# Full-width stationary operand for the count and mix-sum matmuls of the gather path, with the matching row offset in the stores that read the sums

A Trainium2 kernel in raw Bass, reviewed for correctness before it was run.

## The reference

~~~python
import numpy as np
import jax
import jax.numpy as jnp
def _softmax(x, axis=-1):
    return jax.nn.softmax(x, axis=axis)
def _gelu(x):
    return jax.nn.gelu(x, approximate=True)
def _silu(x):
    return jax.nn.silu(x)
def _sigmoid(x):
    return jax.nn.sigmoid(x)
def _layernorm(x, axis=-1, eps=1e-05):
    m = jnp.mean(x, axis=axis, keepdims=True)
    v = jnp.var(x, axis=axis, keepdims=True)
    return (x - m) / jnp.sqrt(v + eps)
def _scatter_add(tgt, idx, src, axis=0):
    return tgt.at[idx].add(src)
def _segment_sum(src, seg, n):
    return jax.ops.segment_sum(src, seg, n)
kernel_name = 'mk_gnn_preln_d1_gnn_r8_da53ee'
def setup_inputs(seed: int=0):
    np.random.seed(seed)
    _w = jnp.asarray
    def _rec_inputs():
        import jax
        import jax.numpy as jnp
        _gk = jax.random.key(seed)
        x = -0.000202 + 1 * jax.random.normal(jax.random.fold_in(_gk, 1), (6250, 128), jnp.float32)
        src = jax.random.randint(jax.random.fold_in(_gk, 2), (200000,), 0, 6250, jnp.int32)
        dst = jnp.minimum((6250 * jax.random.uniform(jax.random.fold_in(_gk, 3), (200000,)) ** 2.0).astype(jnp.int32), 49999)
        _o = jnp.argsort(dst, stable=True)
        src = src[_o]
        dst = dst[_o]
        return (x, src, dst)
    x, src, dst = _rec_inputs()
    def _L0_gnn_setup():
        import jax, jax.numpy as jnp
        import numpy as np
        N_NODES = 6250
        N_EDGES = 50000
        IN_DIM = 128
        HIDDEN = 128
        OUT_DIM = 128
        MIX = 4
        def _gelu(x):
            return jax.nn.gelu(x, approximate=False)
        key = jax.random.key(seed)
        ks = jax.random.split(key, 8)
        X = jax.random.normal(ks[0], (N_NODES, IN_DIM), dtype=jnp.float32)
        edge_index = jax.random.randint(ks[1], (2, N_EDGES), 0, N_NODES, dtype=jnp.int64)
        s = lambda fan_in: 1.0 / np.sqrt(fan_in)
        W1 = jax.random.uniform(ks[2], (HIDDEN, IN_DIM), jnp.float32, -s(IN_DIM), s(IN_DIM))
        b1 = jax.random.uniform(ks[3], (HIDDEN,), jnp.float32, -s(IN_DIM), s(IN_DIM))
        WA = jax.random.uniform(ks[4], (HIDDEN, HIDDEN), jnp.float32, -s(HIDDEN), s(HIDDEN))
        WB = jax.random.uniform(ks[5], (MIX, HIDDEN), jnp.float32, -s(HIDDEN), s(HIDDEN))
        W2 = jax.random.uniform(ks[6], (OUT_DIM, 2 * HIDDEN), jnp.float32, -s(2 * HIDDEN), s(2 * HIDDEN))
        b2 = jax.random.uniform(ks[7], (OUT_DIM,), jnp.float32, -s(2 * HIDDEN), s(2 * HIDDEN))
        return {'X': X, 'edge_index': edge_index, 'W1': W1, 'b1': b1, 'WA': WA, 'WB': WB, 'W2': W2, 'b2': b2}
    _L0_gnn_all = _L0_gnn_setup()
    _L0_gnn_in = {k: v for k, v in _L0_gnn_all.items() if k in ('W1', 'b1', 'WA', 'WB', 'W2', 'b2')}
    del _L0_gnn_all
    return {'x': x, 'src': src, 'dst': dst, 'L0_gnn_W1': _L0_gnn_in['W1'], 'L0_gnn_b1': _L0_gnn_in['b1'], 'L0_gnn_WA': _L0_gnn_in['WA'], 'L0_gnn_WB': _L0_gnn_in['WB'], 'L0_gnn_W2': _L0_gnn_in['W2'], 'L0_gnn_b2': _L0_gnn_in['b2']}
def reference(x, src, dst, L0_gnn_W1, L0_gnn_b1, L0_gnn_WA, L0_gnn_WB, L0_gnn_W2, L0_gnn_b2):
    import jax
    import jax.numpy as jnp
    def _L0_gnn_ref(X, edge_index, W1, b1, WA, WB, W2, b2):
        import jax, jax.numpy as jnp
        import numpy as np
        N_NODES = 6250
        N_EDGES = 50000
        IN_DIM = 128
        HIDDEN = 128
        OUT_DIM = 128
        MIX = 4
        def _gelu(x):
            return jax.nn.gelu(x, approximate=False)
        num_nodes = X.shape[0]
        H = _gelu(X @ W1.T + b1)
        src, dst = (edge_index[0], edge_index[1])
        X_src = H[src]
        W_tar = _gelu(X_src @ WA.T) @ WB.T
        cross = X_src[:, :, None] * W_tar[:, None, :]
        agg = jax.ops.segment_sum(cross, dst, num_segments=num_nodes)
        agg = _gelu(agg)
        out_edge = jnp.einsum('ehm,em->eh', agg[dst], W_tar)
        ones = jnp.ones((src.shape[0],), X.dtype)
        cnt = jax.ops.segment_sum(ones, dst, num_segments=num_nodes)
        agg_node = jax.ops.segment_sum(out_edge, dst, num_segments=num_nodes)
        agg_node = agg_node / jnp.maximum(cnt, 1.0)[:, None]
        feat = _gelu(jnp.concatenate([agg_node, H], axis=1))
        out = feat @ W2.T + b2
        return out
    edge_index = jnp.stack([src, dst])
    h = jnp.maximum(_layernorm(x, axis=-1), 0.0)
    x = x + _L0_gnn_ref(h, edge_index, L0_gnn_W1, L0_gnn_b1, L0_gnn_WA, L0_gnn_WB, L0_gnn_W2, L0_gnn_b2)
    return x
_drawn_inputs = setup_inputs
def setup_inputs(seed=0):
    import zlib
    import numpy as np
    out = dict(_drawn_inputs(seed))
    spreads = {}
    factors = {'L0_gnn_b1': 6.811, 'L0_gnn_WA': 8.0, 'L0_gnn_WB': 8.0}
    for name, (base, spread) in spreads.items():
        noise = np.random.default_rng([zlib.crc32(name.encode()), seed]).standard_normal(out[name].shape)
        drawn = base * np.exp(spread * noise) if base else spread * noise
        out[name] = jnp.asarray(drawn.astype(out[name].dtype))
    for name, factor in factors.items():
        out[name] = (out[name] * factor).astype(out[name].dtype)
    return out
~~~

## The kernel before

This version passed the check below.

Parts that the change does not touch are left out, as marked.

~~~python
import concourse.bass as bass
from concourse import mybir
from contextlib import ExitStack
P = 128
N = 6250
E = 200000
D = 128
MIX = 4
PL = MIX + 1
SPL = 3
NT = -(-N // P)
NCH = -(-NT // 4)
EARLY = 10
AHEAD = 6
CBUFS = 3
NN = NT * P
ET = 1568
GP = 112
GC = ET // GP
PAD_DST = 1 << 20
EPS = 1e-5
RSQRT_BITS = 0x5F3759DF
EDGE = [0, 100, 400, 698, 996, 1294, 1536]
K = len(EDGE) - 1
WIDE = [EDGE[k + 1] - EDGE[k] for k in range(K)]
FROM = [0, 191, 388, 516, 617, 705]
TO = [204, 404, 528, 630, 717, 781]
GSZ = [6, 3, 2, 2, 2, 1]
CWS = [10, 10, 10, 10, 10, 8]
CW = max(CWS)
S = K - 1
LOWEST = EDGE[2]
PITCH = [max(WIDE[2::2]), LOWEST]
SW = max(WIDE[2:])
GROUPS = [(TO[k] - FROM[k]) // GSZ[k] for k in range(K)]
ORDER = list(range(K - 1, -1, -1))
TILE0 = {k: sum(TO[j] - FROM[j] for j in ORDER[:ORDER.index(k)]) for k in ORDER}
GROUP0 = {k: sum(GROUPS[j] for j in ORDER[:ORDER.index(k)]) for k in ORDER}
CTT = sum(TO[k] - FROM[k] for k in range(K))
CGG = sum(GROUPS)
EXACT = 256
GUARD = 8192.0
D0 = EDGE[K]
DT = D0 // P
G0 = 768
G1 = 1564
G = 2
W = 24
TG = G1 - G0
NG = TG // G
NA = N - D0 + W
R = 10
ROW = 140
TP = 2 * (D + MIX)
NP = 1 + SPL * MIX
SLOT = PL * W
EV = MIX + 2
EV_LAST = 2 * MIX
EV_BANK = [2, 4, 5, 6]
MB = 4
EB = 6
HA = 6
HB = 4
LEAD = 16
CROW = LEAD + SPL * MIX * D
CB = 4
AB = 7
NAB = NT // AB
WROWS = MIX * SPL
PRE = 30
GATHERS = [36, 68, 76, 76, 76, 66]
LOW_GROUPS = [0, 14, 13, 7, 0, 0]
assert sum(GATHERS) == NG and len(GATHERS) == S + 1 and DT * P == D0
assert sum(LOW_GROUPS) == GROUPS[0] and len(LOW_GROUPS) == S + 1
GPS = 4
U = GPS * G
STEPS = ET // U
NGG = ET // G
PASSES = -(-N // W)
NACC = N + W
MS = 3
class Count:
    def __init__(self, chunk, index, number, first):
        self.chunk = chunk
        self.index = index
        self.number = number
        self.first = first
        self.size = GSZ[chunk]
        self.key = TILE0[chunk] + GSZ[chunk] * index
class Slot:
    def __init__(self, stage, at, unit, gathers, counts):
        self.stage = stage
        self.at = at
        self.unit = unit
        self.gathers = gathers
        self.counts = counts
def share(n, q, slots):
    return range(n * q // slots, n * (q + 1) // slots) if 0 <= q < slots else range(0)
def weave(a, b):
    at = [((i + 0.5) / len(part), n, x) for n, part in enumerate((a, b)) for i, x in enumerate(part)]
    return [x for _, _, x in sorted(at)]
def schedule():
    out, g0, low, tile, number = [], 0, 0, 0, 0
    for stage in range(S + 1):
        slots = NT if stage else PRE
        k = K - 1 - stage
        mine = [(k, j) for j in range(GROUPS[k])] if k >= 1 else []
        mine = weave(mine, [(0, j) for j in range(low, low + LOW_GROUPS[stage])])
        low += LOW_GROUPS[stage]
        counts = []
        for c, j in mine:
            counts.append(Count(c, j, number, tile))
            number += 1
            tile += GSZ[c]
        first, last = (2, NT - 3) if stage else (0, PRE)
        until = NT - 6 if stage == S else slots
        for q in range(slots):
            out.append(Slot(stage, q, q if stage else None,
                            [g0 + g for g in share(GATHERS[stage], q, until)],
                            [counts[i] for i in share(len(counts), q - first, last - first)]))
        g0 += GATHERS[stage]
    return out
SLOTS = schedule()
KEYS = [c.key + t for slot in SLOTS for c in slot.counts for t in range(c.size)]
BUILT = [sum(len(slot.counts) for slot in SLOTS if slot.stage < s) for s in range(S + 1)]
# ... lines 126 to 135 left out
def gnn_kernel(nc, x, src_e, dst_e, dst_g, w1t, b1, wat, wbt, w2t, b2, out):
# ... lines 137 to 141 left out
    ALU = mybir.AluOpType
    ACT = mybir.ActivationFunctionType
    AX = mybir.AxisListType
    ctx = ExitStack()
    with ctx:
        def sb(name, shape, dt=f32):
            return ctx.enter_context(nc.sbuf_tensor(name, shape, dt))
        def sem(name):
            return ctx.enter_context(nc.semaphore(name))
        def dram(name, shape, dt=f32):
            return nc.dram_tensor(name, shape, dt, kind="Internal").ap()
        table = dram("node_table", [NN, ROW])
        parts = dram("product_parts", [P, NT, CROW], bf16)
        own = dram("own_part", [P, NT, D])
        dense_d = dram("dense_columns", [P, MIX, D0])
        rest_d = dram("gathered_columns", [P, PL, NA])
        sums_d = dram("mix_sums", [NP, NN])
        weights_d = dram("mix_weights", [WROWS, NN], bf16)
        bounds = dram("tile_bounds", [2, ET], i32)
        most_d = dram("largest_counts", [P])
        HALF = NT * PITCH[0] // 2
# ... lines 163 to 166 left out
        counts = [at(b * HALF, NT * PITCH[b] // 2).bitcast(bf16).rearrange("p (a n) -> p a n", n=PITCH[b]) for b in (0, 1)]
        acc = at(ACC0, PL * NA).rearrange("p (m n) -> p m n", m=PL)
        dn = at(0, MIX * D0).rearrange("p (m n) -> p m n", m=MIX)
        assert MIX * D0 <= HALF and NT * D <= ACC0 - HALF
        QW = 3104 + R * ROW + CTT + -(-CTT // 2) + HA * NT * CW // 2 + MIX * SW
        q = sb("q", [P, QW])
        cbuf = q[:, 0:CB * CROW // 2].bitcast(bf16).rearrange("p (b x) -> p b x", b=CB)
        RING0 = CB * CROW // 2
        ring = q[:, RING0:RING0 + R * ROW].rearrange("p (s d) -> p s d", d=ROW)
        ring_b = q[:, RING0:RING0 + R * ROW].bitcast(bf16).rearrange("p (s d) -> p s d", d=2 * ROW)
        KEY0 = RING0 + R * ROW
        nkey_b = q[:, KEY0:KEY0 + CTT]
        KA_WORDS = -(-CTT // 2)
# ... lines 180 to 183 left out
        stage = q[:, STAGE0:STAGE0 + MIX * SW].rearrange("p (m n) -> p m n", m=MIX)
        sstage = sb("sstage", [NP, LOWEST])
        src_g = sb("src_g", [P, TG], i32)
        dloc_g = sb("dloc_g", [P, TG], bf16)
# ... lines 188 to 228 left out
        TAIL = [CBUFS * 4 * MIX * D, CBUFS * 4 * CROW // 2, 2 * 4 * ROW, 32, GC * P]
# ... lines 230 to 239 left out
        EARLY_ZERO = [ACC0, TAIL0 - 2 * GC]
        LAST = range(NCH - CBUFS, NCH)
        ZEROED = 3 + 2 * CBUFS
# ... lines 243 to 255 left out
        FR = max(CGG, NG)
        frow = [big[0:1, MIX * D0 + FR * i:MIX * D0 + FR * (i + 1)] for i in range(2)]
        assert MIX * D0 + 2 * FR <= HALF
        acc_g = at(0, PL * NACC).rearrange("p (m n) -> p m n", m=PL)
        GEN0 = PL * NACC
        src_a = at(GEN0, ET).bitcast(i32)
# ... lines 262 to 269 left out
        x_own = at(HALF, NT * D).rearrange("p (a d) -> p a d", d=D)
        weights = q[0:WROWS, 0:NN // 2].bitcast(bf16)
        sums_n = q[:, NN // 2:NN // 2 + NP * NT].rearrange("p (m a) -> p m a", m=NP)
        assert NN // 2 + NP * NT <= KEY0
        res = q[:, KEY0:KEY0 + 8 * D].rearrange("p (b a d) -> p b a d", b=2, a=4)
        fa = [q[:, KEY0 + 8 * D + 4 * P * i:KEY0 + 8 * D + 4 * P * (i + 1)] for i in (0, 1)]
# ... lines 276 to 286 left out
        ps = ctx.enter_context(nc.psum_tensor("ps", [P, 8, 512], f32))
        XQ = [0, 4, 16, 32, NT]
        XP = len(XQ) - 1
# ... lines 290 to 364 left out
        general_gelu = sem("general_gelu")
        general_stored = sem("general_stored")
        general_loaded = sem("general_loaded")
        chosen = sem("chosen")
        ga_ready = sem("ga_ready")
        sums_stored = sem("sums_stored")
        sums_loaded = sem("sums_loaded")
        weights_ready = sem("weights_ready")
# ... lines 373 to 382 left out
        GBANKS = (0, 7, 1)
        def group_psum(g, c0, c1):
            first = SLOT * (g % 2)
            return ps[:, GBANKS[g // 2 % 2], first + c0:first + c1]
        block = ctx.enter_context(nc.Block())
# ... lines 388 to 393 left out
        ETILES = [(a, min(a + 4, DT)) for a in range(0, DT, 4)] + [(a, min(a + 4, NT)) for a in range(DT, NT, 4)]
        NE = len(ETILES)
        NDENSE = -(-DT // 4)
        def agg(c, m0, m1):
            a0, a1 = ETILES[c]
            if c < NDENSE:
                return dn[:, m0:m1, P * a0:P * a1]
            return acc[:, m0:m1, P * a0 - D0:P * a1 - D0]
        def general_path(eng, step):
            eng.wait_ge(general_ready, 1)
# ... lines 404 to 417 left out
        def _(sp):
# ... lines 419 to 426 left out
            for i in range(2, XP):
                sp.dma_start(x_sb[:, XQ[i]:XQ[i + 1], :], x[:, XQ[i]:XQ[i + 1], :]).then_inc(ld_x[i], 16)
            sp.dma_start(dst_r, dst_e).then_inc(ld_edges, 16)
            sp.dma_start(src_r, src_e[:, 0:TO[K - 1]]).then_inc(ld_edges, 16)
            sp.dma_start(src_g[:, :], src_e[:, G0:G1]).then_inc(ld_src_g, 16)
            sp.wait_ge(bounds_ready, 2)
            sp.dma_start(bounds[0, :].rearrange("(p c) -> p c", c=GC), gmin).then_inc(st_bounds, 16)
            sp.dma_start(bounds[1, :].rearrange("(p c) -> p c", c=GC), gmax).then_inc(st_bounds, 16)
            sp.wait_ge(st_bounds, 32)
            sp.dma_start(tmin_b, bounds[0:1, :].to_broadcast([P, ET])).then_inc(ld_base, 16)
            for c in range(NCH + 3):
                if c < NCH:
                    k = len(tiles(c))
                    sp.wait_ge(h_copied, c + 1)
                    sp.wait_ge(t_copied, c + 1)
                    sp.wait_ge(t_split, c + 1)
                    sp.dma_start(table[cols(c), :].rearrange("(a p) d -> p a d", p=P),
                                 row[:, c % 2, 0:k, :]).then_inc(row_stored[c % 2], 16)
                    sp.wait_ge(own_added, c + 1)
                    sp.dma_start(own[:, 4 * c:4 * c + k, :], x_sb[:, 4 * c:4 * c + k, :]).then_inc(own_stored, 16)
                if c >= 3:
                    b = c - 3
                    k = len(tiles(b))
                    sp.wait_ge(part_lo, b + 1)
                    sp.wait_ge(t_in_parts, b + 1)
                    sp.dma_start(parts[:, 4 * b:4 * b + k, :], c3[:, b % CBUFS, 0:k, :])\
                        .then_inc(parts_stored[b % CBUFS], 16)
            sp.wait_ge(keys_ready, 1)
            for u in range(S * NT):
                s, a = 1 + u // NT, u % NT
                if s == 1 and a % 4 == 0:
                    c = a // 4
                    sp.wait_ge(parts_stored[c % CBUFS], 16 * (c // CBUFS + 1))
                if u >= CB:
                    sp.wait_ge(unit_done, u - CB + 1)
                sp.dma_start(cbuf[:, u % CB, :], parts[:, a, :]).then_inc(cbuf_loaded[u % CB], 16)
                if s >= 2 and a == 4:
                    k = K + 1 - s
                    sp.wait_ge(evacuated, EV * (s - 1))
                    sp.dma_start(dense_d[:, :, EDGE[k]:EDGE[k + 1]], stage[:, :, 0:WIDE[k]]).then_inc(dense_stored, 16)
                    sp.dma_start(sums_d[:, EDGE[k]:EDGE[k + 1]], sstage[:, 0:WIDE[k]]).then_inc(dense_stored, 16)
                if s == S and a == 18:
                    sp.wait_ge(counted, CTT)
                    sp.wait_ge(hot_b_ready, -(-CTT // HB))
                    sp.dma_start(tmin_r, bounds[0:1, :]).then_inc(rows_loaded, 16)
                    sp.dma_start(tmax_r, bounds[1:2, :]).then_inc(rows_loaded, 16)
                    sp.wait_ge(most_ready, NAB + 1)
                    sp.dma_start(most_d.rearrange("(p a) -> p a", a=1), most_p[:, NAB:NAB + 1]).then_inc(most_stored, 16)
                if s == S and a == 24:
                    sp.wait_ge(most_stored, 16)
                    sp.dma_start(most_r, most_d.rearrange("(a p) -> a p", a=1)).then_inc(most_loaded, 16)
                if s == S and a >= 8 and (a - 8) % 6 == 0 and (a - 8) // 6 < S - 1:
                    k = K - 1 - (a - 8) // 6
                    if a == 8:
                        sp.wait_ge(dense_stored, 32 * (S - 1))
                    sp.dma_start(dn[:, :, EDGE[k]:EDGE[k + 1]], dense_d[:, :, EDGE[k]:EDGE[k + 1]]).then_inc(dn_loaded, 16)
            sp.wait_ge(evacuated, EV * (S - 1) + EV_LAST)
            sp.dma_start(sums_d[:, 0:LOWEST], sstage[:, 0:LOWEST]).then_inc(dense_stored, 16)
            with sp.If(flagged(sp) >= 1):
                sp.wait_ge(unit_done, S * NT)
                sp.wait_ge(added, NG)
                sp.wait_ge(dn_loaded, 16 * (S - 1))
                sp.wait_ge(dense_stored, 32 * (S - 1) + 16)
                sp.dma_start(src_a, src_e).then_inc(ld_general, 16)
                sp.dma_start(dloc_a.bitcast(i32), dst_e).then_inc(ld_general, 16)
                sp.dma_start(tmin_a, bounds[0:1, :].to_broadcast([P, ET])).then_inc(ld_general, 16)
                sp.dma_start(tmax_a, bounds[1:2, :]).then_inc(ld_general, 16)
                sp.wait_ge(general_gelu, MIX)
                sp.dma_start(dense_d, acc_g[:, 0:MIX, 0:D0]).then_inc(general_stored, 16)
                sp.dma_start(rest_d, acc_g[:, :, D0:NACC]).then_inc(general_stored, 16)
                sp.dma_start(sums_d[:, 0:D0], acc_g[0:NP, MIX, 0:D0]).then_inc(general_stored, 16)
                sp.wait_ge(general_stored, 48)
                sp.dma_start(dn, dense_d).then_inc(general_loaded, 16)
                sp.dma_start(acc, rest_d).then_inc(general_loaded, 16)
                sp.wait_ge(general_loaded, 32)
            sp.wait_ge(edges_done, 1)
            sp.wait_ge(dn_loaded, 16 * (S - 1))
            sp.wait_ge(dense_stored, 32 * (S - 1) + 16)
            sp.dma_start(sums_d[:, D0:NN], acc[0:NP, MIX, 0:NN - D0]).then_inc(sums_stored, 16)
            sp.sem_inc(edges_done, 1)
            sp.wait_ge(sums_stored, 16)
            sp.dma_start(sums_n, sums_d.rearrange("r (p a) -> p r a", a=NT)).then_inc(sums_loaded, 16)
            sp.wait_ge(unit_done, S * NT)
            sp.wait_ge(own_stored, 16 * NCH)
            for i in range(4):
                a = slice(16 * i, min(16 * i + 16, NT))
                sp.dma_start(x_own[:, a, :], own[:, a, :]).then_inc(own_loaded[i], 16)
            sp.dma_start(w2a_sb, w2t[:, 0, :]).then_inc(ld_w2a, 16)
            sp.wait_ge(weights_ready, 1)
            sp.dma_start(weights_d.rearrange("r (p a) -> p r a", a=NT),
                         parts_n.rearrange("p m s a -> p (m s) a")).then_inc(weights_stored, 16)
            sp.wait_ge(weights_stored, 16)
            sp.dma_start(weights, weights_d).then_inc(weights_loaded, 16)
            for c in range(NE):
                a0, a1 = ETILES[c]
                sp.wait_ge(res_ready, c + 1)
                sp.dma_start(out[:, a0:a1, :], res[:, c % 2, 0:a1 - a0, :]).then_inc(res_stored[c % 2], 16)
            sp.wait_ge(res_stored[0], 16 * ((NE + 1) // 2))
            sp.wait_ge(res_stored[1], 16 * (NE // 2))
        @block.gpsimd
        def _(pool):
            pool.memset(ident, 0.0).then_inc(consts, 1)
            pool.iota(iota[:, :], [[1, W]], base=0, channel_multiplier=0,
                      allow_small_or_imprecise_dtypes=True).then_inc(consts, 1)
            pool.iota(iota_a[:, :], [[1, NT * CW]], base=0, channel_multiplier=0,
                      allow_small_or_imprecise_dtypes=True).then_inc(consts, 1)
            pool.iota(iota_b[:, :], [[1, P]], base=0, channel_multiplier=0,
                      allow_small_or_imprecise_dtypes=True).then_inc(consts, 1)
            pool.wait_ge(consts, 4)
            pool.affine_select(out=ident, in_=ident, compare_op=ALU.not_equal, fill=1.0,
                               base=0, pattern=[[-1, P]], channel_multiplier=1).then_inc(consts, 1)
            pool.memset(ones[:, :], 1.0).then_inc(consts, 1)
            pool.memset(zero[:, :], 0.0).then_inc(consts, 1)
            for k in range(K + 1):
                pool.memset(edge_t[:, k:k + 1], float(EDGE[k])).then_inc(smalls, 1)
            for k in range(K):
                pool.memset(edge_t[:, K + 2 + k:K + 3 + k], float(EDGE[k + 1] - CWS[k])).then_inc(smalls, 1)
            pool.memset(edge_t[:, K + 1:K + 2], float(RSQRT_BITS)).then_inc(smalls, 1)
            pool.memset(shifts[:, 0:1], 1).then_inc(smalls, 1)
            pool.memset(shifts[:, 1:2], P.bit_length() - 1).then_inc(smalls, 1)
            pool.memset(row_b[:, :, :, TP:2 * ROW], 0.0).then_inc(row_set, 1)
            pool.memset(c3[:, :, :, 0:LEAD], 0.0).then_inc(row_set, 1)
            pool.wait_ge(row_set, 2)
            pool.memset(row_b[:, :, :, TP:TP + 1], 1.0).then_inc(row_set, 1)
            pool.memset(big[:, EARLY_ZERO[0]:EARLY_ZERO[1]], 0.0).then_inc(early_zeroed, 1)
            pool.wait_ge(ld_b2, 16)
            pool.wait_ge(row_set, 3)
            for c in range(NCH + 4):
                if c < NCH:
                    k = len(tiles(c))
                    pool.wait_ge(z_ready, c + 1)
                    pool.tensor_tensor(x_sb[:, 4 * c:4 * c + k, :], x_sb[:, 4 * c:4 * c + k, :],
                                       b2_sb[:, None, :].to_broadcast([P, k, D]), ALU.add).then_inc(b2_added, 1)
                if c >= 4:
                    b = c - 4
                    k = len(tiles(b))
                    t = row[:, b % 2, 0:k, D:D + MIX]
                    rest = left[:, 0, 0:MIX * k].rearrange("p (a m) -> p a m", m=MIX)
                    def part(s):
                        return row_b[:, b % 2, 0:k, TP + 1 + MIX * s:TP + 1 + MIX * (s + 1)]
                    pool.wait_ge(t_copied, b + 1)
                    if b >= 2:
                        pool.wait_ge(t_in_parts, b - 1)
                    pool.tensor_copy(part(0), t).then_inc(t_high, 1)
                    pool.wait_ge(t_high, b + 1)
                    pool.wait_ge(t_split, b)
                    pool.tensor_tensor(rest, t, part(0), ALU.subtract).then_inc(t_left, 1)
                    pool.wait_ge(t_left, b + 1)
                    pool.tensor_copy(part(1), rest).then_inc(t_mid, 1)
# ... lines 576 to 621 left out
        def _(act):
            def normalise(c):
# ... lines 624 to 626 left out
                for j, a in enumerate(tiles(c)):
                    last = nc.scalar.activation(z[c % 2][:, j, :], x_sb[:, a, :], ACT.Identity,
                                                scale=rstd[:, a:a + 1], bias=mv[:, a, 0:1])
                last.then_inc(z_ready, 1)
            def clear(b, a0, a1, c0=0):
                rows = at(b * HALF + a0 * PITCH[b] // 2, (a1 - a0) * PITCH[b] // 2)
# ... lines 633 to 710 left out
            def hot_batch(b):
# ... lines 712 to 714 left out
                for i in range(n):
                    t = KEYS[HB * b + i]
                    last = nc.scalar.activation(hot_b[:, b % 2, i, :], iota_b[:, :], ACT.Abs, bias=nkey_b[:, t:t + 1])
                last.then_inc(off_ready, 1)
                act.wait_ge(off_ready, b + 1)
                nc.scalar.activation(hot_b[:, b % 2, 0:n, :], hot_b[:, b % 2, 0:n, :], ACT.Relu,
                                     bias=ones[:, :], scale=-1.0).then_inc(hot_b_ready, 1)
            def evacuate(b, to):
                n = moving(b)[1] - moving(b)[0]
                for m in range(MIX):
                    nc.scalar.activation(to[:, m, 0:n], ps[:, 3 + m, 0:n], ACT.Gelu).then_inc(evacuated, 1)
                    for _, c0, c1 in sum_columns(b)[m:m + 1]:
                        nc.scalar.activation(sstage[:, c0:c1], ps[0:NP, 3 + m, n:n + c1 - c0],
                                             ACT.Copy).then_inc(evacuated, 1)
            first_slot = {}
# ... lines 730 to 761 left out
            with act.If(flagged(act) >= 1):
# ... lines 763 to 770 left out
                for m in range(MIX):
                    nc.scalar.activation(acc_g[:, m, 0:D0], acc_g[:, m, 0:D0], ACT.Gelu).then_inc(general_gelu, 1)
            act.wait_ge(edges_done, 2)
            ahead = AHEAD
# ... lines 775 to 795 left out
        def _(v):
# ... lines 797 to 861 left out
            def gather_keys():
                link(nc.vector.tensor_reduce(low_g, tmin_b[:, G0:G1].rearrange("p (j t) -> p j t", t=G),
                                             axis=AX.X, op=ALU.min))
                chained()
                link(nc.vector.tensor_scalar_max(low_g, low_g, float(D0)))
                chained()
                link(nc.vector.tensor_tensor(dloc_g[:, :].rearrange("p (j t) -> p j t", t=G),
                                             dst_r[:, G0:G1].rearrange("p (j t) -> p j t", t=G),
                                             low_g[:, :, None].to_broadcast([P, NG, G]), ALU.subtract))
                link(nc.vector.tensor_scalar_add(base_g[:, :], low_g[0:1, :], -float(D0)))
            v.wait_ge(smalls, 2 * K + 4)
            moments(0, 4)
# ... lines 874 to 876 left out
            for c in range(NCH + 6):
# ... lines 878 to 924 left out
                if 5 <= c < NCH + 5:
# ... lines 926 to 928 left out
                    v.wait_ge(t_split, b + 1)
                    nc.vector.tensor_copy(c3[:, b % CBUFS, 0:k, 0:NP],
                                          row_b[:, b % 2, 0:k, TP:TP + NP]).then_inc(t_in_parts, 1)
                    nc.vector.tensor_tensor(cf[:, b % CBUFS, 0:k, :, :], cf[:, b % CBUFS, 0:k, :, :],
                                            c3[:, b % CBUFS, 0:k, LEAD:LEAD + MIX * D]
# ... lines 934 to 961 left out
            def add_group(g):
# ... lines 963 to 965 left out
                else:
                    v.wait_ge(added, g)
                to = acc[:, :, bass.ds(starts_g.pop(g), W)]
                nc.vector.tensor_tensor(to, to, group_psum(g, 0, SLOT)
                                        .rearrange("p (m w) -> p m w", w=W), ALU.add).then_inc(added, 1)
            def add_counts(c):
# ... lines 972 to 990 left out
            def check_bounds():
# ... lines 992 to 1016 left out
                chained()
                link(nc.vector.tensor_scalar_max(lg, lg, float(D0)))
                chained()
                link(nc.vector.tensor_tensor(hg, hg, lg, ALU.subtract))
# ... lines 1021 to 1034 left out
            for slot in SLOTS:
# ... lines 1036 to 1050 left out
                for g in slot.gathers:
                    starts_g[g] = column(regs_g[g % 6], base_g[:, g:g + 1], N - D0)
                    if g % 2 == 1 and g + 1 < NG:
                        make_eq(g + 1)
# ... lines 1055 to 1081 left out
            with v.If(flagged(v) >= 1):
# ... lines 1083 to 1103 left out
                with v.Fori(0, PASSES) as w:
                    with v.If(widest >= w * W):
                        with v.Fori(0, STEPS) as i:
# ... lines 1107 to 1109 left out
                            def add(j):
                                v.wait_ge(group_summed, GPS * n + NG + j + 1)
                                v.wait_ge(added, GPS * n + NG + j)
                                to = acc_g[:, :, bass.ds(starts[j], W)]
                                nc.vector.tensor_tensor(to, to, ps[:, GBANKS[j % MS], 0:SLOT]
                                                        .rearrange("p (m w) -> p m w", w=W), ALU.add)\
                                    .then_inc(added, 1)
# ... lines 1117 to 1159 left out
            for c in range(NE + 1):
# ... lines 1161 to 1166 left out
                        v.wait_ge(spread, t + 1)
                        pair = agg(c, 2 * h, 2 * h + 2)
                        nc.vector.tensor_tensor(pair, pair, ps[:, 2 * (t % 3):2 * (t % 3) + 2, 0:k], ALU.mult)\
                            .then_inc(prod_ready, 1)
                if c >= 1:
                    v.wait_ge(pair_ready, c)
                    nc.vector.tensor_tensor(agg(c - 1, 0, 1), agg(c - 1, 0, 1), agg(c - 1, 1, 2),
                                            ALU.add).then_inc(node_ready, 1)
        @block.tensor
        def _(pe):
            pe.wait_ge(consts, 7)
            pe.wait_ge(ld_w, 80)
            for c in range(NCH + 3):
                if c < NCH:
                    pe.wait_ge(z_ready, c + 1)
                    if c >= 2:
                        pe.wait_ge(hn_ready, c - 1)
                    for j in range(len(tiles(c))):
                        last = nc.tensor.transpose(ps[:, c % 2, P * j:P * j + P], z[c % 2][:, j, :], ident)
                    last.then_inc(zt_ready, 1)
                if 1 <= c < NCH + 1:
                    b = c - 1
                    k = P * len(tiles(b))
                    pe.wait_ge(hn_ready, b + 1)
                    if b >= 1:
                        pe.wait_ge(ht_ready, b)
                    nc.tensor.matmul(ps[:, 2, 0:k], w1_sb, hn[b % 2][:, 0:k], start=True, stop=True)\
                        .then_inc(h_ready, 1)
                if 2 <= c < NCH + 2:
                    b = c - 2
                    k = P * len(tiles(b))
                    pe.wait_ge(ht_ready, b + 1)
                    if b >= 1:
                        pe.wait_ge(gu_ready, b)
                    nc.tensor.matmul(ps[:, 3, 0:k], wa_sb, ht[b % 3][:, 0:k], start=True, stop=True)\
                        .then_inc(u_ready, 1)
                if c >= 3:
                    b = c - 3
                    k = len(tiles(b))
                    if b >= 2:
                        pe.wait_ge(h_copied, b - 1)
                    pe.wait_ge(gu_ready, b + 1)
                    for j in range(k):
                        nc.tensor.transpose(ps[:, 4 + b % 2, P * j:P * j + P], ht[b % 3][:, P * j:P * j + P], ident)
                    if b > 0:
                        pe.wait_ge(t_copied, b)
                    for j in range(k):
                        last = nc.tensor.matmul(ps[:, 6, MIX * j:MIX * j + MIX], gu[b % 2][:, P * j:P * j + P],
                                                wb_sb[:, :], start=True, stop=True)
                    last.then_inc(rows_ready, 1)
                    if b > 0:
                        pe.wait_ge(own_added, b)
                    pe.wait_ge(gh_ready, b + 1)
                    for j in range(k):
                        last = nc.tensor.matmul(ps[:, 7, P * j:P * j + P], gh[b % 2][:, P * j:P * j + P], w2b_sb,
                                                start=True, stop=True)
                    last.then_inc(own_ready, 1)
            pe.wait_ge(hn_ready, NCH)
            pe.wait_ge(ht_ready, NCH)
            pe.wait_ge(gu_ready, NCH)
            pe.wait_ge(h_copied, NCH)
            pe.wait_ge(t_copied, NCH)
            pe.wait_ge(own_added, NCH)
            for g in range(4):
                nc.tensor.matmul(group_psum(g, 0, SLOT), zero[:, :], zero[:, 0:SLOT], start=True, stop=True)
            def sum_group(o, b, e, s):
                for t in range(G):
                    nc.tensor.matmul(o[:, 0:MIX * W], ring[:, s + t, 0:D], mask[:, b, t, :, :],
                                     start=(t == 0), stop=(t == G - 1))
                for t in range(G):
                    last = nc.tensor.matmul(o[0:NP, MIX * W:SLOT], ring_b[:, s + t, TP:TP + NP],
                                            eq[:, e, t, :], start=(t == 0), stop=(t == G - 1))
                last.then_inc(group_summed, 1)
            def fill(bank):
                nc.tensor.matmul(ps[:, 3 + bank, :], zero[:, :], zero[:, None, :].to_broadcast([P, 4, P]),
                                 start=True, stop=True)
            for slot in SLOTS:
                s = slot.stage
                if s == 0:
                    fill(0)
                for g in slot.gathers:
                    pe.wait_ge(masks_ready, g + 1)
                    if g >= 4 and g % 2 == 0:
                        pe.wait_ge(added, g - 2)
                    sum_group(group_psum(g, 0, SLOT), g % MB, g % EB, G * g % R)
                for c in slot.counts:
                    n = NT * CWS[c.chunk]
                    if c.number >= 2:
                        pe.wait_ge(counts_added, c.number - 1)
                    for t in range(c.size):
                        ct = c.first + t
                        pe.wait_ge(hot_a_ready, ct + 1)
                        pe.wait_ge(hot_b_ready, ct // HB + 1)
                        nc.tensor.matmul(ps[:, 1 + c.number % 2, 0:n], hot_b[:, ct // HB % 2, ct % HB, :],
                                         hot_a[:, ct % HA, 0:n], start=(t == 0), stop=(t == c.size - 1))\
                            .then_inc(counted, 1)
                    if s == 0:
                        fill(1 + c.number % 2)
                if s >= 1:
                    k, a = K - s, slot.unit
                    u = NT * (s - 1) + a
                    c0, c1 = moving(k)
                    n = c1 - c0
                    sums = {m: (d0, d1) for m, d0, d1 in sum_columns(k)}
                    c = cbuf[:, u % CB, :]
                    pe.wait_ge(cbuf_loaded[u % CB], 16 * (u // CB + 1))
                    if a == 0:
                        pe.wait_ge(counts_added, BUILT[s])
                    for m in range(MIX):
                        if a == 0 and s >= 2:
                            pe.wait_ge(evacuated, EV * (s - 2) + EV_BANK[m])
                        for part in range(SPL):
                            last = nc.tensor.matmul(ps[:, 3 + m, 0:n], c[:, LEAD + P * (MIX * part + m):LEAD + P * (MIX * part + m + 1)],
                                                    counts[k % 2][:, a, c0:c1], start=(a == 0 and part == 0),
                                                    stop=(a == NT - 1 and part == SPL - 1))
                            if m in sums and part == 0:
                                d0, d1 = sums[m]
                                nc.tensor.matmul(ps[:, 3 + m, n:n + d1 - d0], c[:, 0:P],
                                                 counts[k % 2][:, a, c0 + d0:c0 + d1], start=False, stop=False)
                    last.then_inc(unit_done, 1)
            with pe.If(flagged(pe) >= 1):
                def step(i, n):
                    for j in range(GPS):
                        pe.wait_ge(masks_ready, GPS * n + NG + j + 1)
                        sum_group(ps[:, GBANKS[j % MS], 0:SLOT], j % MS, j % MS, G * j)
                general_path(pe, step)
            pe.wait_ge(weights_loaded, 16)
            pe.wait_ge(ld_w2a, 16)
            pe.wait_ge(chosen, 5)
            pe.wait_ge(edges_done, 2)
            for c in range(NE + 2):
                if c < NE:
                    a0, a1 = ETILES[c]
                    for h in range(2):
                        t = 2 * c + h
                        if t >= 3:
                            pe.wait_ge(prod_ready, t - 2)
                        for b in range(2):
                            last = nc.tensor.matmul(ps[:, 2 * (t % 3) + b, 0:P * (a1 - a0)], choose[:, 2 * h + b, :],
                                                    weights[:, P * a0:P * a1], start=True, stop=True)
                        last.then_inc(spread, 1)
                if c >= 2:
                    b = c - 2
# ... lines 1310 to 1312 left out
                    if b >= 2:
                        pe.wait_ge(res_ready, b - 1)
                    nc.tensor.matmul(ps[:, 6 + b % 2, 0:P * (a1 - a0)], unit,
                                     x_own[:, a0:a1, :].rearrange("p a d -> p (a d)"), start=True, stop=False)
                    pe.wait_ge(fa_ready, b + 1)
                    for j in range(a1 - a0):
                        last = nc.tensor.matmul(ps[:, 6 + b % 2, P * j:P * j + P], fa[b % 2][:, P * j:P * j + P],
                                                w2a_sb, start=False, stop=(j == a1 - a0 - 1))
                    last.then_inc(out_ready, 1)
_OUT = "out_dram"
def kernel(x, src, dst, L0_gnn_W1, L0_gnn_b1, L0_gnn_WA, L0_gnn_WB, L0_gnn_W2, L0_gnn_b2):
# ... lines 1324 to 1346 left out
    for name, a in laid_out.items():
        arrays[f"in_{name}"] = a = _np.ascontiguousarray(a)
        args.append(nc.dram_tensor(f"in_{name}", a.shape, _mybir.dt.from_np(a.dtype), kind="ExternalInput").ap())
    out = nc.dram_tensor(_OUT, (P, NT, D), _mybir.dt.float32, kind="ExternalOutput").ap()
# ... lines 1351 to 1354 left out
~~~

## The change

The gather path sums thirteen bf16 columns per edge (a one and three parts of each of the four mix weights) with a stationary operand only 13 columns wide. The change widens it to the last 128 bf16 columns of the gathered row, so that every weight load is a full 128-column non-fp32 load, the shape that takes the fast weight load. The thirteen useful sums then land in PSUM and accumulator partitions 112 to 124, and the two stores to `sums_d` read them there. The other output rows are not used for the final values.

~~~diff
--- before.py
+++ after.py
@@ -51,8 +51,10 @@
 NA = N - D0 + W
 R = 10
 ROW = 140
 TP = 2 * (D + MIX)
+TS = 2 * ROW - P
+SR = TP - TS
 NP = 1 + SPL * MIX
 SLOT = PL * W
 EV = MIX + 2
 EV_LAST = 2 * MIX
@@ -493,17 +495,17 @@
                 sp.dma_start(tmax_a, bounds[1:2, :]).then_inc(ld_general, 16)
                 sp.wait_ge(general_gelu, MIX)
                 sp.dma_start(dense_d, acc_g[:, 0:MIX, 0:D0]).then_inc(general_stored, 16)
                 sp.dma_start(rest_d, acc_g[:, :, D0:NACC]).then_inc(general_stored, 16)
-                sp.dma_start(sums_d[:, 0:D0], acc_g[0:NP, MIX, 0:D0]).then_inc(general_stored, 16)
+                sp.dma_start(sums_d[:, 0:D0], acc_g[SR:SR + NP, MIX, 0:D0]).then_inc(general_stored, 16)
                 sp.wait_ge(general_stored, 48)
                 sp.dma_start(dn, dense_d).then_inc(general_loaded, 16)
                 sp.dma_start(acc, rest_d).then_inc(general_loaded, 16)
                 sp.wait_ge(general_loaded, 32)
             sp.wait_ge(edges_done, 1)
             sp.wait_ge(dn_loaded, 16 * (S - 1))
             sp.wait_ge(dense_stored, 32 * (S - 1) + 16)
-            sp.dma_start(sums_d[:, D0:NN], acc[0:NP, MIX, 0:NN - D0]).then_inc(sums_stored, 16)
+            sp.dma_start(sums_d[:, D0:NN], acc[SR:SR + NP, MIX, 0:NN - D0]).then_inc(sums_stored, 16)
             sp.sem_inc(edges_done, 1)
             sp.wait_ge(sums_stored, 16)
             sp.dma_start(sums_n, sums_d.rearrange("r (p a) -> p r a", a=NT)).then_inc(sums_loaded, 16)
             sp.wait_ge(unit_done, S * NT)
@@ -1233,9 +1235,9 @@
                 for t in range(G):
                     nc.tensor.matmul(o[:, 0:MIX * W], ring[:, s + t, 0:D], mask[:, b, t, :, :],
                                      start=(t == 0), stop=(t == G - 1))
                 for t in range(G):
-                    last = nc.tensor.matmul(o[0:NP, MIX * W:SLOT], ring_b[:, s + t, TP:TP + NP],
+                    last = nc.tensor.matmul(o[:, MIX * W:SLOT], ring_b[:, s + t, TS:TS + P],
                                             eq[:, e, t, :], start=(t == 0), stop=(t == G - 1))
                 last.then_inc(group_summed, 1)
             def fill(bank):
                 nc.tensor.matmul(ps[:, 3 + bank, :], zero[:, :], zero[:, None, :].to_broadcast([P, 4, P]),
~~~

## The check

The check is the build for the chip, then a run in the instruction-level simulator with its race detector on. The run must end, and the outputs must be finite and agree with the reference within bounds. The ways it can end:

A. it passes
B. a data race: two accesses to the same memory (SBUF, PSUM or DRAM) that nothing orders, a PSUM bank conflict among them
C. a semaphore race: a wait that different increments can meet, or an increment or clear that is not ordered with a wait and can change what the wait sees
D. deadlock or hang: instructions wait on each other for ever, whether the build finds the cycle, the simulator stops, or the run times out
E. NaN or inf turns up in an output or on the way
F. wrong values: finite, but they differ from the reference by more than the check allows
G. a read of memory that was never written or still holds another tile's data, or an access out of bounds
H. the build refuses the kernel: no space, an operand or instruction that the hardware rules do not allow, or a check of the builder such as low-precision accumulation
I. the chip stops the program with an error

## The review, before the run

**Indices.** `ROW = 140` gives 280 bf16 columns. `TP = 264`, `TS = 280 - 128 = 152`, `SR = 112`, and `SR + NP = 125`, which is within 128. Stationary column 112 is bf16 column 264, the 1.0, and columns 113 to 124 are the twelve parts. Columns 125 to 127 are the zeros from `pool.memset(row_b[:, :, :, TP:2 * ROW], 0.0)`. Both stores to `sums_d` that read plane `MIX` moved to `acc[SR:SR + NP, MIX, ...]` and `acc_g[SR:SR + NP, MIX, ...]`. The column count `NN - D0 = 4736` fits in `NA = 4738`.

**Ordering.** `ring` is already read over `0:D` by the fp32 matmuls of the same group, behind `masks_ready`. `group_summed` still rides on the last matmul. The reuse wait `pe.wait_ge(added, g - 2)` is unchanged. The `MIX * W` matmuls already write all four quadrants of the bank, so the wider output opens no new bank conflict. Increment counts are the same as before.

**PSUM bits.** The Trainium skill's PSUM page says a starting matmul clears bits, not data, over its bank and quadrants. The widened start now clears all four quadrants instead of the first. The 96 columns of this group are complete by then, and the neighbouring slot has no open accumulation. This is safe.

**Builder rules.** The operand has 128 stationary columns in bf16 and 24 output columns inside one bank, at partition 0. A DMA starting at partition 112 raises no visible problem. The skill's tensor-engine page asks for a full 128-column non-fp32 weight for the fast load, and this matches.

**Contents of the widened operand.** This place deserves the least trust. Bf16 columns 152 to 263 are not bf16 data. They are the halves of the fp32 words `ring[:, s, 76:132]`: 52 columns of H and the four fp32 mix weights. The odd positions are high halves and hold sane truncated values. The 56 even positions are low mantissa halves, whose bits are close to random.

A low half has an all-ones bf16 exponent about once in 256, which makes it NaN or, rarely, infinite. One group has 2 × 128 rows, so 256 × 56 / 256 gives about 56 such values. There are 398 groups, so the first group meets them almost surely. H and the weights are kept at fp32 precision: the dense path splits its products into `SPL = 3` parts to preserve it.

The moving operand `eq` cannot mask them, because 0 × NaN is NaN. One bad entry in stationary column m makes output row m NaN in all 24 columns. Many even rows below 112 of `o[:, MIX * W:SLOT]` therefore turn NaN. `add_group` then reads all 128 partitions of `group_psum(g, 0, SLOT)` and adds them into `acc[:, :, ...]`, so NaN also enters SBUF plane `MIX`.

The old form wrote only `o[0:NP, ...]`. The other rows kept the zeros of the starting `zero` matmuls, so the same full-width add was finite. The dense path's wide operand `c[:, 0:P]` is different: its extra columns are genuine bf16 product parts.

**Does the NaN reach the output?** Output rows of a matmul are independent, so rows 112 to 124 remain exact. The visible consumers of `agg` use planes 0 to 3, and the two changed stores to `sums_d` take only rows 112 to 124. The final values should be right if nothing objects to non-finite intermediates. A simulator that checks the results of instructions stops at the first group's sum matmul, or at the `add_group` that reads it. No line clears or skips the garbage rows.

**Other suspicions.** A hidden reader of `acc[0:NP, MIX]` would give wrong values; none is visible. The general path is behind `flagged(...) >= 1` and carries the same hazard and the same offset. All 140 words of a gathered row are stored to `table`, so the extra columns are not unwritten memory.

Chances: A 24%, B 1%, C 1%, D 1%, E 68%, F 2%, G 1%, H 1%, I 1%.

Forecast: E

## The result

The version produced NaN or inf.

~~~text
NonfiniteError: q has 32 nan elements, 0.1953125%
~~~

## The repair

A later version passed the same check. Against the failing version:

~~~diff
--- before.py
+++ after.py
@@ -46,20 +46,18 @@
 G1 = 1564
 G = 2
 W = 24
 TG = G1 - G0
 NG = TG // G
 NA = N - D0 + W
 R = 10
 ROW = 140
 TP = 2 * (D + MIX)
-TS = 2 * ROW - P
-SR = TP - TS
 NP = 1 + SPL * MIX
 SLOT = PL * W
 EV = MIX + 2
 EV_LAST = 2 * MIX
 EV_BANK = [2, 4, 5, 6]
 MB = 4
 EB = 6
 HA = 6
 HB = 4
@@ -490,27 +488,27 @@
                 sp.wait_ge(dn_loaded, 16 * (S - 1))
                 sp.wait_ge(dense_stored, 32 * (S - 1) + 16)
                 sp.dma_start(src_a, src_e).then_inc(ld_general, 16)
                 sp.dma_start(dloc_a.bitcast(i32), dst_e).then_inc(ld_general, 16)
                 sp.dma_start(tmin_a, bounds[0:1, :].to_broadcast([P, ET])).then_inc(ld_general, 16)
                 sp.dma_start(tmax_a, bounds[1:2, :]).then_inc(ld_general, 16)
                 sp.wait_ge(general_gelu, MIX)
                 sp.dma_start(dense_d, acc_g[:, 0:MIX, 0:D0]).then_inc(general_stored, 16)
                 sp.dma_start(rest_d, acc_g[:, :, D0:NACC]).then_inc(general_stored, 16)
-                sp.dma_start(sums_d[:, 0:D0], acc_g[SR:SR + NP, MIX, 0:D0]).then_inc(general_stored, 16)
+                sp.dma_start(sums_d[:, 0:D0], acc_g[0:NP, MIX, 0:D0]).then_inc(general_stored, 16)
                 sp.wait_ge(general_stored, 48)
                 sp.dma_start(dn, dense_d).then_inc(general_loaded, 16)
                 sp.dma_start(acc, rest_d).then_inc(general_loaded, 16)
                 sp.wait_ge(general_loaded, 32)
             sp.wait_ge(edges_done, 1)
             sp.wait_ge(dn_loaded, 16 * (S - 1))
             sp.wait_ge(dense_stored, 32 * (S - 1) + 16)
-            sp.dma_start(sums_d[:, D0:NN], acc[SR:SR + NP, MIX, 0:NN - D0]).then_inc(sums_stored, 16)
+            sp.dma_start(sums_d[:, D0:NN], acc[0:NP, MIX, 0:NN - D0]).then_inc(sums_stored, 16)
             sp.sem_inc(edges_done, 1)
             sp.wait_ge(sums_stored, 16)
             sp.dma_start(sums_n, sums_d.rearrange("r (p a) -> p r a", a=NT)).then_inc(sums_loaded, 16)
             sp.wait_ge(unit_done, S * NT)
             sp.wait_ge(own_stored, 16 * NCH)
             for i in range(4):
                 a = slice(16 * i, min(16 * i + 16, NT))
                 sp.dma_start(x_own[:, a, :], own[:, a, :]).then_inc(own_loaded[i], 16)
             sp.dma_start(w2a_sb, w2t[:, 0, :]).then_inc(ld_w2a, 16)
@@ -1225,38 +1223,41 @@
                     last.then_inc(own_ready, 1)
             pe.wait_ge(hn_ready, NCH)
             pe.wait_ge(ht_ready, NCH)
             pe.wait_ge(gu_ready, NCH)
             pe.wait_ge(h_copied, NCH)
             pe.wait_ge(t_copied, NCH)
             pe.wait_ge(own_added, NCH)
             for g in range(4):
                 nc.tensor.matmul(group_psum(g, 0, SLOT), zero[:, :], zero[:, 0:SLOT], start=True, stop=True)
-            def sum_group(o, b, e, s):
+            def sum_products(o, b, s):
                 for t in range(G):
                     nc.tensor.matmul(o[:, 0:MIX * W], ring[:, s + t, 0:D], mask[:, b, t, :, :],
                                      start=(t == 0), stop=(t == G - 1))
+            def sum_factors(o, e, s):
                 for t in range(G):
-                    last = nc.tensor.matmul(o[:, MIX * W:SLOT], ring_b[:, s + t, TS:TS + P],
+                    last = nc.tensor.matmul(o[0:NP, MIX * W:SLOT], ring_b[:, s + t, TP:TP + NP],
                                             eq[:, e, t, :], start=(t == 0), stop=(t == G - 1))
                 last.then_inc(group_summed, 1)
             def fill(bank):
                 nc.tensor.matmul(ps[:, 3 + bank, :], zero[:, :], zero[:, None, :].to_broadcast([P, 4, P]),
                                  start=True, stop=True)
             for slot in SLOTS:
                 s = slot.stage
                 if s == 0:
                     fill(0)
                 for g in slot.gathers:
                     pe.wait_ge(masks_ready, g + 1)
                     if g >= 4 and g % 2 == 0:
                         pe.wait_ge(added, g - 2)
-                    sum_group(group_psum(g, 0, SLOT), g % MB, g % EB, G * g % R)
+                    sum_products(group_psum(g, 0, SLOT), g % MB, G * g % R)
+                    for f in range(g - 1 if g % 2 else g, g + 1) if g % 2 or g == NG - 1 else ():
+                        sum_factors(group_psum(f, 0, SLOT), f % EB, G * f % R)
                 for c in slot.counts:
                     n = NT * CWS[c.chunk]
                     if c.number >= 2:
                         pe.wait_ge(counts_added, c.number - 1)
                     for t in range(c.size):
                         ct = c.first + t
                         pe.wait_ge(hot_a_ready, ct + 1)
                         pe.wait_ge(hot_b_ready, ct // HB + 1)
                         nc.tensor.matmul(ps[:, 1 + c.number % 2, 0:n], hot_b[:, ct // HB % 2, ct % HB, :],
@@ -1284,19 +1285,20 @@
                             if m in sums and part == 0:
                                 d0, d1 = sums[m]
                                 nc.tensor.matmul(ps[:, 3 + m, n:n + d1 - d0], c[:, 0:P],
                                                  counts[k % 2][:, a, c0 + d0:c0 + d1], start=False, stop=False)
                     last.then_inc(unit_done, 1)
             with pe.If(flagged(pe) >= 1):
                 def step(i, n):
                     for j in range(GPS):
                         pe.wait_ge(masks_ready, GPS * n + NG + j + 1)
-                        sum_group(ps[:, GBANKS[j % MS], 0:SLOT], j % MS, j % MS, G * j)
+                        sum_products(ps[:, GBANKS[j % MS], 0:SLOT], j % MS, G * j)
+                        sum_factors(ps[:, GBANKS[j % MS], 0:SLOT], j % MS, G * j)
                 general_path(pe, step)
             pe.wait_ge(weights_loaded, 16)
             pe.wait_ge(ld_w2a, 16)
             pe.wait_ge(chosen, 5)
             pe.wait_ge(edges_done, 2)
             for c in range(NE + 2):
                 if c < NE:
                     a0, a1 = ETILES[c]
                     for h in range(2):
~~~

## Which parts matter

Each of these was run through the same check:

- only the part of the repair at lines 499 to 499 (from `sp.dma_start(sums_d[:, 0:D0], acc_g[SR:SR + NP, MIX, 0:D0]).then_inc(g`) of the failing version: produced NaN or inf, as before
- only the part of the repair at lines 507 to 507 (from `sp.dma_start(sums_d[:, D0:NN], acc[SR:SR + NP, MIX, 0:NN - D0]).then_i`) of the failing version: produced NaN or inf, as before
- only the part of the repair at lines 1238 to 1239 (from `for t in range(G):`) of the failing version: deadlocked ("DeadlockException: Deadlock detected! / simulate(): machine quiescent with 17 timeline(s) still parked — deadlock: /   core 0 I-1052: parked on SemWait { wait: SyncWait { sync_type: semaphore, id: 169, ant_name: Some("group_summed"), wait_mode: sem_ge_imm, wait_value: Some(1), wait_reg: None }, receive_overhead_ns: 8 }")
- the repair without its part at lines 55 to 56 (from `TS = 2 * ROW - P`) of the failing version: passed the check

## Why

**Fault.** The change replaces the stationary operand `ring_b[:, s + t, TP:TP + NP]` with `ring_b[:, s + t, TS:TS + P]`. With `ROW = 140`, `TP = 264` and `TS = 152`, the operand covers bf16 columns 152 to 279. Only columns 264 to 279 hold values written as bf16: the 1.0, the twelve parts and the zero padding. Columns 152 to 263 are the two halves of the fp32 words 76 to 131, which are 52 values of the node row and the four mix weights.

The high half of an fp32 word is a sane truncated bf16. The low half is mantissa bits, close to random. Any low half whose eight exponent bits are all ones is a NaN, or an inf when its seven fraction bits are zero.

**The message.** `ring_b` is a view of the SBUF tensor `q`, which the message names. 32 elements at 0.1953125% means 16384 elements, which is 128 × 128. That is the size of this operand. The fp32 operand `ring[:, s + t, 0:D]` and the dense operands taken from `cbuf`, another view of `q`, have the same size, but the kernel before read them unchanged and passed.

The expected count also fits. 56 low halves times 128 partitions is 7168, and one in 256 gives 28; the tool found 32. So the stop is read here as the check of the matmul's input in SBUF, before its result in PSUM matters. The message names no instruction, so which group's matmul it was is not settled.

**Repair.** The line that removes the fault is the restored `last = nc.tensor.matmul(o[0:NP, MIX * W:SLOT], ring_b[:, s + t, TP:TP + NP],`. Its thirteen columns all hold real bf16 values, so no fp32 word is read under the wrong dtype. This cures the cause and does more than quiet the check. The price is that the wide weight load is given up.

The two store lines go back from `SR:SR + NP` to `0:NP` because the sums are again in rows 0 to 12. Each alone still ended in NaN or inf, as it leaves the wide operand in place. They are companions: with the narrow operand and the old `SR` rows, the stores would take rows the sum matmul never wrote. That combination was not run.

The part at lines 1238 to 1239, run alone, deadlocked. This fits the inserted `def sum_factors(o, e, s):`, which cuts the function in two. In code order, `sum_group` would then issue only the product matmuls. The factor matmuls and `last.then_inc(group_summed, 1)` would sit in a function that nothing calls. The wait for `group_summed` at 1 that the message prints is then never met; the message does not name the engine that waits. That run never reads the wide operand, so it says nothing about whether narrowing alone cures.

Deleting `TS` and `SR` is irrelevant: the repair without that part passed. The split into `sum_products` and `sum_factors`, and the pairing of factors over two groups, are not needed against the NaN. The kernel before had the undivided `sum_group` with the narrow operand and the `0:NP` stores, and it passed. Reverting the three changed places is therefore a repair that has been run.

**Not settled.** No run shows whether the final outputs would have been right had the simulator gone on. A wide operand in `sum_group` whose extra columns are real bf16 values or zeros was also not run.

## On a chip

On the lines shown it would probably do no harm to the result: the skill's account of the array has each stationary column form its own output row, so NaN would enter even rows below 112 of plane `MIX` while the two changed stores to `sums_d` read rows 112 to 124. Part of the kernel is left out and no chip run is shown, so a reader of those rows elsewhere is not excluded.

## The review in hindsight

The forecast was right. The deciding step was to ask what the extra columns hold: "Bf16 columns 152 to 263 are not bf16 data", followed by the one-in-256 rate for a low half. Its figure of about 56 per two-matmul group is 28 per operand, against the 32 reported.

One detail was probably off. The review expected "A simulator that checks the results of instructions" and traced the NaN through PSUM into `acc`. The message names `q`, and its count fits the 128 × 128 operand, so the stop is read as coming at the input. The 24% left for A rested on the harmless rows going unexamined; a check on operands makes the fate of those rows irrelevant.

## What to carry to other kernels

When an operand is widened to reach a faster shape, list what every added column holds and under which dtype it was written. Full-precision fp32 words seen through a bf16 view give low halves that are NaN or inf about once in 256, so an operand of a few thousand such halves will almost surely hold some. That no line shown brings the matching output rows into the final values did not help here, because this simulator stopped on non-finite values in an SBUF tensor that fit the matmul's operand.
